# Reordering of the scalar engine's work in the unrolled attention loop: clamps, sign counts, head evacuations and normalisations

A Trainium2 kernel in raw Bass, reviewed for correctness before it was run.

## The reference

~~~python
import numpy as np
import jax
import jax.numpy as jnp
def _softmax(x, axis=-1):
    return jax.nn.softmax(x, axis=axis)
def _gelu(x):
    return jax.nn.gelu(x, approximate=True)
def _silu(x):
    return jax.nn.silu(x)
def _sigmoid(x):
    return jax.nn.sigmoid(x)
def _layernorm(x, axis=-1, eps=1e-05):
    m = jnp.mean(x, axis=axis, keepdims=True)
    v = jnp.var(x, axis=axis, keepdims=True)
    return (x - m) / jnp.sqrt(v + eps)
def _scatter_add(tgt, idx, src, axis=0):
    return tgt.at[idx].add(src)
def _segment_sum(src, seg, n):
    return jax.ops.segment_sum(src, seg, n)
kernel_name = 'mk_sandwich_d1_jaxref_r4_55cc02'
def setup_inputs(seed: int=0):
    np.random.seed(seed)
    _w = jnp.asarray
    def _L0_attn_setup():
        import jax, jax.numpy as jnp
        import numpy as np
        D_MODEL = 256
        N_HEADS = 16
        NUM_PATTERN = 32
        HEAD_DIM = D_MODEL // N_HEADS
        def sparsemax(z):
            S = z.shape[-1]
            z_sorted = -jnp.sort(-z, axis=-1)
            cum = jnp.cumsum(z_sorted, axis=-1)
            k = jnp.arange(1, S + 1, dtype=z.dtype)
            support = 1.0 + k * z_sorted > cum
            k_sup = jnp.sum(support, axis=-1, keepdims=True)
            cum_sel = jnp.take_along_axis(cum, k_sup - 1, axis=-1)
            tau = (cum_sel - 1.0) / k_sup.astype(z.dtype)
            return jnp.maximum(z - tau, 0.0)
        key = jax.random.key(seed)
        ks = jax.random.split(key, 10)
        s = 1.0 / np.sqrt(D_MODEL)
        inp = {'query': jax.random.normal(ks[0], (8, 1024, D_MODEL), dtype=jnp.float32), 'key_param': jax.random.normal(ks[1], (1, NUM_PATTERN, D_MODEL), dtype=jnp.float32), 'Wq': jax.random.normal(ks[2], (D_MODEL, N_HEADS * HEAD_DIM), dtype=jnp.float32) * s, 'bq': jnp.zeros((N_HEADS * HEAD_DIM,), dtype=jnp.float32), 'Wk': jax.random.normal(ks[3], (D_MODEL, N_HEADS * HEAD_DIM), dtype=jnp.float32) * s, 'bk': jnp.zeros((N_HEADS * HEAD_DIM,), dtype=jnp.float32), 'Wv': jax.random.normal(ks[4], (N_HEADS * HEAD_DIM, N_HEADS * HEAD_DIM), dtype=jnp.float32) * s, 'bv': jnp.zeros((N_HEADS * HEAD_DIM,), dtype=jnp.float32), 'Wo': jax.random.normal(ks[5], (N_HEADS * HEAD_DIM, D_MODEL), dtype=jnp.float32) * s, 'bo': jnp.zeros((D_MODEL,), dtype=jnp.float32)}
        return inp
    _L0_attn_in = _L0_attn_setup()
    def _L0_ffn_setup():
        import jax, jax.numpy as jnp
        import numpy as np
        B, L, D = (4, 512, 256)
        H = 16
        E = 16
        NS = 16
        S = NS // E
        F = 1024
        EPS = 1e-05
        def _layernorm(x, g, b):
            mu = jnp.mean(x, axis=-1, keepdims=True)
            var = jnp.mean(jnp.square(x - mu), axis=-1, keepdims=True)
            return (x - mu) * jax.lax.rsqrt(var + EPS) * g + b
        def _mha(q, k, v, Wq, bq, Wk, bk, Wv, bv, Wo, bo):
            Bq, Lq, Dm = q.shape
            dh = Dm // H
            qh = (q @ Wq + bq).reshape(Bq, Lq, H, dh)
            kh = (k @ Wk + bk).reshape(Bq, -1, H, dh)
            vh = (v @ Wv + bv).reshape(Bq, -1, H, dh)
            scores = jnp.einsum('bqhd,bkhd->bhqk', qh, kh) / jnp.asarray(np.sqrt(dh), q.dtype)
            attn = jax.nn.softmax(scores, axis=-1)
            out = jnp.einsum('bhqk,bkhd->bqhd', attn, vh).reshape(Bq, Lq, Dm)
            return out @ Wo + bo
        key = jax.random.key(seed)
        ks = jax.random.split(key, 32)
        s = 0.02
        d = {}
        d['x'] = jax.random.normal(ks[0], (B, L, D), jnp.float32)
        d['slot_query'] = jax.random.normal(ks[1], (1, NS, D), jnp.float32) * 0.01
        for i, nm in enumerate(['d_Wq', 'd_Wk', 'd_Wv', 'd_Wo']):
            d[nm] = jax.random.normal(ks[2 + i], (D, D), jnp.float32) * s
        for nm in ['d_bq', 'd_bk', 'd_bv', 'd_bo']:
            d[nm] = jnp.zeros((D,), jnp.float32)
        for i, nm in enumerate(['c_Wq', 'c_Wk', 'c_Wv', 'c_Wo']):
            d[nm] = jax.random.normal(ks[6 + i], (D, D), jnp.float32) * s
        for nm in ['c_bq', 'c_bk', 'c_bv', 'c_bo']:
            d[nm] = jnp.zeros((D,), jnp.float32)
        d['e_ln_g'] = jnp.ones((E, D), jnp.float32)
        d['e_ln_b'] = jnp.zeros((E, D), jnp.float32)
        d['e_W1'] = jax.random.normal(ks[10], (E, D, F), jnp.float32) * s
        d['e_b1'] = jnp.zeros((E, F), jnp.float32)
        d['e_Wg'] = jax.random.normal(ks[11], (E, D, F), jnp.float32) * s
        d['e_bg'] = jnp.zeros((E, F), jnp.float32)
        d['e_W2'] = jax.random.normal(ks[12], (E, F, D), jnp.float32) * s
        d['e_b2'] = jnp.zeros((E, D), jnp.float32)
        return d
    _L0_ffn_in = _L0_ffn_setup()
    _d = {'L0_attn_query': _L0_attn_in['query'], 'L0_attn_key_param': _L0_attn_in['key_param'], 'L0_attn_Wq': _L0_attn_in['Wq'], 'L0_attn_bq': _L0_attn_in['bq'], 'L0_attn_Wk': _L0_attn_in['Wk'], 'L0_attn_bk': _L0_attn_in['bk'], 'L0_attn_Wv': _L0_attn_in['Wv'], 'L0_attn_bv': _L0_attn_in['bv'], 'L0_attn_Wo': _L0_attn_in['Wo'], 'L0_attn_bo': _L0_attn_in['bo'], 'L0_ffn_slot_query': _L0_ffn_in['slot_query'], 'L0_ffn_d_Wq': _L0_ffn_in['d_Wq'], 'L0_ffn_d_Wk': _L0_ffn_in['d_Wk'], 'L0_ffn_d_Wv': _L0_ffn_in['d_Wv'], 'L0_ffn_d_Wo': _L0_ffn_in['d_Wo'], 'L0_ffn_d_bq': _L0_ffn_in['d_bq'], 'L0_ffn_d_bk': _L0_ffn_in['d_bk'], 'L0_ffn_d_bv': _L0_ffn_in['d_bv'], 'L0_ffn_d_bo': _L0_ffn_in['d_bo'], 'L0_ffn_c_Wq': _L0_ffn_in['c_Wq'], 'L0_ffn_c_Wk': _L0_ffn_in['c_Wk'], 'L0_ffn_c_Wv': _L0_ffn_in['c_Wv'], 'L0_ffn_c_Wo': _L0_ffn_in['c_Wo'], 'L0_ffn_c_bq': _L0_ffn_in['c_bq'], 'L0_ffn_c_bk': _L0_ffn_in['c_bk'], 'L0_ffn_c_bv': _L0_ffn_in['c_bv'], 'L0_ffn_c_bo': _L0_ffn_in['c_bo'], 'L0_ffn_e_ln_g': _L0_ffn_in['e_ln_g'], 'L0_ffn_e_ln_b': _L0_ffn_in['e_ln_b'], 'L0_ffn_e_W1': _L0_ffn_in['e_W1'], 'L0_ffn_e_b1': _L0_ffn_in['e_b1'], 'L0_ffn_e_Wg': _L0_ffn_in['e_Wg'], 'L0_ffn_e_bg': _L0_ffn_in['e_bg'], 'L0_ffn_e_W2': _L0_ffn_in['e_W2'], 'L0_ffn_e_b2': _L0_ffn_in['e_b2']}
    _x0 = _d['L0_attn_query']
    _d['L0_attn_query'] = jax.random.normal(jax.random.fold_in(jax.random.key(seed), 1), (2, 2048, 256), dtype=_x0.dtype)
    del _x0
    return _d
def reference(L0_attn_query, L0_attn_key_param, L0_attn_Wq, L0_attn_bq, L0_attn_Wk, L0_attn_bk, L0_attn_Wv, L0_attn_bv, L0_attn_Wo, L0_attn_bo, L0_ffn_slot_query, L0_ffn_d_Wq, L0_ffn_d_Wk, L0_ffn_d_Wv, L0_ffn_d_Wo, L0_ffn_d_bq, L0_ffn_d_bk, L0_ffn_d_bv, L0_ffn_d_bo, L0_ffn_c_Wq, L0_ffn_c_Wk, L0_ffn_c_Wv, L0_ffn_c_Wo, L0_ffn_c_bq, L0_ffn_c_bk, L0_ffn_c_bv, L0_ffn_c_bo, L0_ffn_e_ln_g, L0_ffn_e_ln_b, L0_ffn_e_W1, L0_ffn_e_b1, L0_ffn_e_Wg, L0_ffn_e_bg, L0_ffn_e_W2, L0_ffn_e_b2):
    def _L0_attn_ref(query, key_param, Wq, bq, Wk, bk, Wv, bv, Wo, bo):
        import jax, jax.numpy as jnp
        import numpy as np
        D_MODEL = 256
        N_HEADS = 16
        NUM_PATTERN = 32
        HEAD_DIM = D_MODEL // N_HEADS
        def sparsemax(z):
            S = z.shape[-1]
            z_sorted = -jnp.sort(-z, axis=-1)
            cum = jnp.cumsum(z_sorted, axis=-1)
            k = jnp.arange(1, S + 1, dtype=z.dtype)
            support = 1.0 + k * z_sorted > cum
            k_sup = jnp.sum(support, axis=-1, keepdims=True)
            cum_sel = jnp.take_along_axis(cum, k_sup - 1, axis=-1)
            tau = (cum_sel - 1.0) / k_sup.astype(z.dtype)
            return jnp.maximum(z - tau, 0.0)
        B, L, _ = query.shape
        S = key_param.shape[1]
        H, E = (N_HEADS, HEAD_DIM)
        D = HEAD_DIM
        k = jnp.broadcast_to(key_param, (B, S, D_MODEL))
        queries = (query @ Wq + bq).reshape(B, L, H, E)
        keys_flat = k @ Wk + bk
        values = (keys_flat @ Wv + bv).reshape(B, S, H, D)
        keys = keys_flat.reshape(B, S, H, E)
        scale = 1.0 / np.sqrt(E)
        scores = jnp.einsum('blhe,bshe->bhls', queries, keys)
        A = sparsemax(scale * scores)
        out = jnp.einsum('bhls,bshd->blhd', A, values)
        out = jnp.transpose(out, (0, 2, 1, 3)).reshape(B, L, H * D)
        return out @ Wo + bo
    def _L0_ffn_ref(x, slot_query, d_Wq, d_Wk, d_Wv, d_Wo, d_bq, d_bk, d_bv, d_bo, c_Wq, c_Wk, c_Wv, c_Wo, c_bq, c_bk, c_bv, c_bo, e_ln_g, e_ln_b, e_W1, e_b1, e_Wg, e_bg, e_W2, e_b2):
        import jax, jax.numpy as jnp
        import numpy as np
        B, L, D = (4, 512, 256)
        H = 16
        E = 16
        NS = 16
        S = NS // E
        F = 1024
        EPS = 1e-05
        def _layernorm(x, g, b):
            mu = jnp.mean(x, axis=-1, keepdims=True)
            var = jnp.mean(jnp.square(x - mu), axis=-1, keepdims=True)
            return (x - mu) * jax.lax.rsqrt(var + EPS) * g + b
        def _mha(q, k, v, Wq, bq, Wk, bk, Wv, bv, Wo, bo):
            Bq, Lq, Dm = q.shape
            dh = Dm // H
            qh = (q @ Wq + bq).reshape(Bq, Lq, H, dh)
            kh = (k @ Wk + bk).reshape(Bq, -1, H, dh)
            vh = (v @ Wv + bv).reshape(Bq, -1, H, dh)
            scores = jnp.einsum('bqhd,bkhd->bhqk', qh, kh) / jnp.asarray(np.sqrt(dh), q.dtype)
            attn = jax.nn.softmax(scores, axis=-1)
            out = jnp.einsum('bhqk,bkhd->bqhd', attn, vh).reshape(Bq, Lq, Dm)
            return out @ Wo + bo
        Bx = x.shape[0]
        q = jnp.broadcast_to(slot_query, (Bx, NS, D))
        o = q + _mha(q, x, x, d_Wq, d_bq, d_Wk, d_bk, d_Wv, d_bv, d_Wo, d_bo)
        os = o.reshape(Bx, E, S, D)
        h = _layernorm(os, e_ln_g[None, :, None, :], e_ln_b[None, :, None, :])
        u = jax.nn.silu(jnp.einsum('besd,edf->besf', h, e_W1) + e_b1[None, :, None, :])
        g = jax.nn.silu(jnp.einsum('besd,edf->besf', h, e_Wg) + e_bg[None, :, None, :])
        y = jnp.einsum('besf,efd->besd', u * g, e_W2) + e_b2[None, :, None, :]
        o = o + y.reshape(Bx, NS, D)
        out = _mha(x, o, o, c_Wq, c_bq, c_Wk, c_bk, c_Wv, c_bv, c_Wo, c_bo)
        return out
    x = L0_attn_query
    x = x + _layernorm(_L0_attn_ref(_layernorm(x, axis=-1), L0_attn_key_param, L0_attn_Wq, L0_attn_bq, L0_attn_Wk, L0_attn_bk, L0_attn_Wv, L0_attn_bv, L0_attn_Wo, L0_attn_bo), axis=-1)
    x = x + _layernorm(_L0_ffn_ref(_layernorm(x, axis=-1), L0_ffn_slot_query, L0_ffn_d_Wq, L0_ffn_d_Wk, L0_ffn_d_Wv, L0_ffn_d_Wo, L0_ffn_d_bq, L0_ffn_d_bk, L0_ffn_d_bv, L0_ffn_d_bo, L0_ffn_c_Wq, L0_ffn_c_Wk, L0_ffn_c_Wv, L0_ffn_c_Wo, L0_ffn_c_bq, L0_ffn_c_bk, L0_ffn_c_bv, L0_ffn_c_bo, L0_ffn_e_ln_g, L0_ffn_e_ln_b, L0_ffn_e_W1, L0_ffn_e_b1, L0_ffn_e_Wg, L0_ffn_e_bg, L0_ffn_e_W2, L0_ffn_e_b2), axis=-1)
    return x
_drawn_inputs = setup_inputs
def setup_inputs(seed=0):
    import zlib
    import numpy as np
    out = dict(_drawn_inputs(seed))
    spreads = {'L0_attn_bq': (0.0, 0.1),
     'L0_attn_bk': (0.0, 0.1),
     'L0_attn_bv': (0.0, 0.1),
     'L0_attn_bo': (0.0, 0.1),
     'L0_ffn_d_bq': (0.0, 0.8),
     'L0_ffn_d_bk': (0.0, 2.0),
     'L0_ffn_d_bv': (0.0, 0.37),
     'L0_ffn_d_bo': (0.0, 0.1),
     'L0_ffn_c_bq': (0.0, 0.8),
     'L0_ffn_c_bk': (0.0, 2.0),
     'L0_ffn_c_bv': (0.0, 2.0),
     'L0_ffn_c_bo': (0.0, 0.729),
     'L0_ffn_e_ln_g': (1.0, 0.6),
     'L0_ffn_e_ln_b': (0.0, 0.8),
     'L0_ffn_e_b1': (0.0, 0.8),
     'L0_ffn_e_bg': (0.0, 0.8),
     'L0_ffn_e_b2': (0.0, 0.624)}
    factors = {'L0_ffn_slot_query': 8.0,
     'L0_ffn_d_Wq': 8.0,
     'L0_ffn_d_Wk': 8.0,
     'L0_ffn_d_Wv': 8.0,
     'L0_ffn_d_Wo': 2.887,
     'L0_ffn_c_Wq': 8.0,
     'L0_ffn_c_Wk': 8.0,
     'L0_ffn_e_W1': 8.0,
     'L0_ffn_e_Wg': 8.0,
     'L0_ffn_e_W2': 8.0}
    for name, (base, spread) in spreads.items():
        noise = np.random.default_rng([zlib.crc32(name.encode()), seed]).standard_normal(out[name].shape)
        drawn = base * np.exp(spread * noise) if base else spread * noise
        out[name] = jnp.asarray(drawn.astype(out[name].dtype))
    for name, factor in factors.items():
        out[name] = (out[name] * factor).astype(out[name].dtype)
    return out
~~~

## The kernel before

This version passed the check below.

Parts that the change does not touch are left out, as marked.

~~~python
from contextlib import ExitStack
import concourse.bass as bass
from concourse import mybir
ALU = mybir.AluOpType
ACT = mybir.ActivationFunctionType
F32 = mybir.dt.float32
BF16 = mybir.dt.bfloat16
I32 = mybir.dt.int32
AX_X = mybir.AxisListType.X
P = 128
D = 256
C = D // P
NB, L = 2, 2048
NH, DH = 16, 16
NS = 32
NE, FF = 16, 1024
J = FF // P
TG = 4
GT = TG * P
NG = NB * L // GT
GB = L // GT
KT = L // P
HR = TG * NH
TOP = 8
EPS = 1e-5
FIXES = NS - TOP
EB = 3
SCALE = DH ** -0.5
def build(nc, A, out):
    with ExitStack() as ctx:
        def sb(name, shape, dt=F32):
            return ctx.enter_context(nc.sbuf_tensor(name, shape, dt))
        def sem(name):
            return ctx.enter_context(nc.semaphore(name))
        bank = [ctx.enter_context(nc.psum_tensor(f"bank{i}", [P, 512], F32)) for i in range(8)]
# ... lines 36 to 78 left out
        ABQ, ABK, ABV, DBQ, DBK, DBV, CBQ, CBK, CBV = range(9)
# ... lines 80 to 255 left out
        PREP = M_WD
        (D_GT, D_Z, D_H, D_SLOT, D_T) = range(1, 6)
        ND = D_T
        (S_G, S_GT, S_ZM, S_H, S_SLOT, S_T) = range(1, 7)
        MS = 6
        NMX = 2 * GB + 2
        CP = PREP + 2 * ND
        CS = PREP + 2 * MS
# ... lines 264 to 363 left out
                pool.tensor_tensor(rstd[:, k, :], veps[:, k, :], mhalf[:, :], ALU.pow).then_inc(root[k], 1)
                pool.wait_ge(root[k], i + 1)
                pool.tensor_tensor(shift[:, k, :], shift[:, k, :], rstd[:, k, :], ALU.mult).then_inc(rst[k], 1)
            def values(g):
                b = g // GB
                for t in range(TG):
                    if g > 0:
                        pool.wait_ge(h_ps, g * TG + (t + 1 - TG))
                    pool.tensor_tensor(bdh[:, t, :, :].rearrange("p a (j e) -> p (a j) e", e=DH),
                                       vrep[:, g * TG + t - b * NH, :].unsqueeze(1).broadcast_to([P, 16, DH]),
                                       jmask[:, :, :].rearrange("p a j -> p (a j)").unsqueeze(2).broadcast_to([P, 16, DH]),
                                       ALU.mult).then_inc(bd_ready, 1)
            def lower(i, b):
                pool.wait_ge(tau_ready, i + 1)
                z3 = scr[b][:, :, bass.ds(i * TG - b * KT, TG), :]
                pool.tensor_tensor(z3, z3, tauf[:, :].rearrange("p (h t) -> p h t", h=NH).unsqueeze(3)
                                   .broadcast_to([P, NH, TG, NS]), ALU.subtract).then_inc(lowered, 1)
            def slot_root(b):
                pool.wait_ge(smean, 2 * b + 2)
                pool.tensor_scalar(sveps[:, :], smv[:, 1:2], EPS, None, ALU.add).then_inc(srst, 1)
                pool.wait_ge(srst, 2 * b + 1)
                pool.tensor_tensor(srstd[:, :], sveps[:, :], mhalf[0:NE, 0:1], ALU.pow).then_inc(srst, 1)
            roots(0, 0)
            roots(0, 1)
            with pool.Fori(0, GB) as i:
                roots(0, i + 2)
                lower(i, 0)
            pool.wait_ge(dve_part, PREP)
            for i in range(GB, NG):
                g = i - GB
                values(g)
                if g > 0:
                    roots(1, g - 1)
                if i + 2 < NG:
                    roots(0, i + 2)
                if g > 0:
                    roots(2, g - 1)
                lower(i, 1)
            for g in range(GB, NG + 1):
                if g < NG:
                    values(g)
                roots(1, g - 1)
                roots(2, g - 1)
            slot_root(0)
            slot_root(1)
            def lay_by(it, q, first=False):
                if not first:
                    pool.wait_ge(up_ps, it * 6 + 2 * (q - 2))
                pool.tensor_copy(hcol[:, q, :, 0:NB], hidT[:, :, :, bass.ds(it * 3 + q, 1)].rearrange("p c b o -> p c (b o)"))\
                    .then_inc(hcol_ready, 1)
            pool.wait_ge(dve_part, PREP + 2 * MS)
            pool.memset(hcol, 0.0).then_inc(consts, 1)
            pool.wait_ge(consts, 15 + TOP)
            for q in range(EB):
                lay_by(0, q, first=True)
            with pool.Fori(1, NE // EB) as it:
                for q in range(EB):
                    lay_by(it, q)
            for q in range(NE % EB):
                lay_by(NE // EB, q)
            def weigh(j, q):
                pool.wait_ge(c_rs, j + 1)
                pv = prob[:, q, :, :].rearrange("p t (h e) -> p (t h) e", e=NE)
                pool.tensor_tensor(pv, pv, crs[:, :].unsqueeze(2).broadcast_to([P, HR, NE]), ALU.mult)\
                    .then_inc(c_prob, 1)
            def out_roots(j):
                hold(c_mean, j * TG + TG)
                pool.tensor_scalar(veps[:, 0, :], mv[:, 0, :, 1], EPS, None, ALU.add).then_inc(c_vare, 1)
                pool.tensor_scalar(shift[:, 0, :], mv[:, 0, :, 0], -1.0, None, ALU.mult).then_inc(c_vare, 1)
                pool.wait_ge(c_vare, j * 2 + 2)
                pool.tensor_tensor(rstd[:, 0, :], veps[:, 0, :], mhalf[:, :], ALU.pow).then_inc(c_root, 1)
                pool.wait_ge(c_root, j + 1)
                pool.tensor_tensor(shift[:, 0, :], shift[:, 0, :], rstd[:, 0, :], ALU.mult).then_inc(c_rst, 1)
            def add_stream(j, q):
                pool.wait_ge(c_norm, j * TG + TG)
                pool.tensor_tensor(co[:, q, :, :], co[:, q, :, :], x[:, bass.ds(j * TG, TG), :], ALU.add)\
                    .then_inc(c_out, 1)
            def combine(j, q):
                weigh(j, q)
                add_stream(j - 2, q)
                out_roots(j - 1)
            weigh(0, 0)
            weigh(1, 1)
            out_roots(0)
            with pool.Fori(1, NG // 2) as h:
                combine(h * 2, 0)
                combine(h * 2 + 1, 1)
            add_stream(NG - 2, 0)
            out_roots(NG - 1)
            add_stream(NG - 1, 1)
        @block.scalar
        def _(act):
            first_lot = [
                (kp, A['L0_attn_key_param'][0]), (sq[:, :], A['L0_ffn_slot_query'][0]), (b2, A['L0_ffn_e_b2']),
                (bvrow, A['L0_attn_bv'].rearrange("(o d) -> o d", o=1))]
            for v, name in enumerate(('L0_attn_bq', 'L0_attn_bk', 'L0_attn_bv', 'L0_ffn_d_bq', 'L0_ffn_d_bk',
                                      'L0_ffn_d_bv', 'L0_ffn_c_bq', 'L0_ffn_c_bk', 'L0_ffn_c_bv')):
                first_lot.append((brow[2 * v:2 * v + 2, :], A[name].rearrange("(m p) -> m p", p=P)))
            for a, name in ((0, 'L0_attn_bo'), (1, 'L0_ffn_c_bo')):
                first_lot.append((bo3[:, a, :], A[name].rearrange("(o d) -> o d", o=1).broadcast_to([3, D])))
            for w, name, form in ((aWq, 'L0_attn_Wq', "(p c) n -> p c n"), (aWk, 'L0_attn_Wk', "(p c) n -> p c n"),
                                  (aWv, 'L0_attn_Wv', "(c p) n -> p c n"), (aWo[:, :, :], 'L0_attn_Wo', "(c p) n -> p c n"),
                                  (dWq, 'L0_ffn_d_Wq', "(p c) n -> p c n"), (dWk, 'L0_ffn_d_Wk', "(p c) n -> p c n")):
                first_lot.append((w, A[name].rearrange(form, c=C)))
            assert len(first_lot) == N_W1
            for dst, src in first_lot:
                act.dma_start(dst, src).then_inc(w_in, 16)
            def scaled(k, t, dst, src):
                return act.activation(dst, src, ACT.Identity, bias=shift[:, k, t:t + 1], scale=rstd[:, k, t:t + 1])
            def norm_y(i, guard=True):
                act.wait_ge(rst[0], i + 1)
                if guard:
                    act.wait_ge(yT_ps, i)
                for t in range(TG):
                    scaled(0, t, y[:, t, :], xin[:, t, :]).then_inc(y_ready, 1)
            def put_yT(i, guard=True):
                act.wait_ge(yT_ps, i + 1)
                if guard:
                    act.wait_ge(z_ps, i * TG)
                for c in range(C):
                    act.activation(yT[:, c, :], bT[c][:, :], ACT.Copy).then_inc(yT_sb, 1)
            def put_scores(i, b, tiles):
                for t in tiles:
                    act.wait_ge(z_ps, i * TG + (t + 1))
                    act.activation(scr[b][:, :, bass.ds(i * TG + (t - b * KT), 1), :].rearrange("p h o s -> p (h o) s"),
                                   bZ[t % 2][:, :].rearrange("p (h s) -> p h s", h=NH), ACT.Copy).then_inc(z_sb, 1)
            def clamp(i):
                act.wait_ge(diff, i + 1)
                act.activation(d[:, :], d[:, :], ACT.Relu).then_inc(relued, 1)
            def signs(i, b):
                act.wait_ge(lowered, i + 1)
                act.activation(above[:, :].rearrange("p (h t s) -> p h t s", h=NH, t=TG),
                               scr[b][:, :, bass.ds(i * TG - b * KT, TG), :], ACT.Sign, bias=tiny[:, 0:1],
                               accum_out=ahead[:, bass.ds(i, 1)]).then_inc(signed, 1)
            def put_heads(g, steps=range(TG + 2)):
                for t in steps:
                    n = g * TG + t
                    if t < TG:
                        act.wait_ge(a_ps, n + 1)
                        if n >= 2:
                            act.wait_ge(h_ps, n - 1)
                        act.activation(aT[:, t % 2, :], bA[t % 2][:, :], ACT.Relu).then_inc(a_sb, 1)
                    if 1 <= t < TG + 1:
                        act.wait_ge(h_ps, n)
                        if n >= 3:
                            act.wait_ge(o_ps, n - 2)
                        act.activation(hoT[:, n % 2, :, :].rearrange("p m n -> p (m n)"), psH, ACT.Copy).then_inc(h_sb, 1)
                    if t >= 2:
                        act.wait_ge(o_ps, n - 1)
                        if t == 2 and g >= 2:
                            act.wait_ge(x_new, g - 1)
                        act.activation(o[:, g % 2, t - 2, :], psO, ACT.Copy).then_inc(o_sb, 1)
            def norm_o(g):
                act.wait_ge(rst[1], g + 1)
                for t in range(TG):
                    scaled(1, t, o[:, g % 2, t, :], o[:, g % 2, t, :]).then_inc(o_norm, 1)
            def second_norm(g):
                act.wait_ge(rst[2], g + 1)
                if g == GB:
                    act.wait_ge(g_ps, KT // 2)
                for t in range(TG):
                    scaled(2, t, yn[:, (g % GB) * TG + t, :], x[:, g * TG + t, :]).then_inc(yn_ready, 1)
            def put_norm(g):
                b, at = g // GB, (g % GB) * GT
                act.wait_ge(ynT_ps, g + 1)
                for c in range(C):
                    act.activation(ynT[:, b, c, at:at + GT], bT[c][:, :], ACT.Copy).then_inc(ynT_sb, 1)
                for m in range(2):
                    act.wait_ge(s_ps, g * 2 + (m + 1))
                    act.activation(s_all[:, m, at:at + GT], bA[m][:, :], ACT.Identity,
                                   bias=dconst[:, m:m + 1]).then_inc(s_sb, 1)
            def exponentials(b):
                for m in range(2):
                    act.wait_ge(maxed, NMX * (b + 1))
                    act.activation(s_all[:, m, :], s_all[:, m, :], ACT.Exp, bias=nmax[:, m:m + 1],
                                   accum_out=ssum[:, m:m + 1]).then_inc(exped, 1)
            def put_probabilities(b):
                for k in range(KT // 2):
                    n = b * (KT // 2) + k
                    act.wait_ge(pT_ps, n + 1)
                    if n >= 2:
                        act.wait_ge(g_ps, n - 1)
                    act.activation(pT[:, k % 2, :], bA[k % 2][:, :], ACT.Copy).then_inc(pT_sb, 1)
            norm_y(0, guard=False)
            put_yT(0, guard=False)
            norm_y(1)
            put_scores(0, 0, range(TG))
            put_yT(1)
            put_scores(1, 0, range(2))
            with act.Fori(0, GB - 2) as i:
                clamp(i)
                norm_y(i + 2)
                put_scores(i + 1, 0, range(2, TG))
                put_yT(i + 2)
                put_scores(i + 2, 0, range(2))
                signs(i, 0)
            for i in range(GB - 2, NG):
                g = i - GB
                if g >= 0:
                    put_heads(g, range(1))
                if g >= 0:
                    put_heads(g, range(1, 2))
                clamp(i)
                if g >= 0:
                    put_heads(g, range(2, 3))
                if i + 1 < NG:
                    put_scores(i + 1, (i + 1) // GB, range(2, TG))
                if g > 0:
                    norm_o(g - 1)
                if i + 2 < NG:
                    norm_y(i + 2)
                if g >= 0:
                    put_heads(g, range(3, TG + 2))
                if i + 2 < NG:
                    put_yT(i + 2)
                if g > 0:
                    second_norm(g - 1)
                if g > 0:
                    put_norm(g - 1)
                if i + 2 < NG:
                    put_scores(i + 2, (i + 2) // GB, range(2))
                signs(i, i // GB)
            for g in range(GB, NG):
                norm_o(g - 1)
                if g == GB + 1:
                    put_heads(g)
                    exponentials(0)
                    put_probabilities(0)
                second_norm(g - 1)
                if g != GB + 1:
                    put_heads(g)
                put_norm(g - 1)
            norm_o(NG - 1)
            second_norm(NG - 1)
            put_norm(NG - 1)
            exponentials(1)
            put_probabilities(1)
            with act.Fori(0, NE) as e:
                act.wait_ge(pred, e + 1)
                act.activation(gate, pre, ACT.Silu).then_inc(silued, 1)
            def exps(j, q):
                act.wait_ge(c_sub, j * 2 + 2)
                act.activation(prob[:, q, :, :], prob[:, q, :, :], ACT.Exp).then_inc(c_exp, 1)
            def outs(j, q, guard=True):
                for u in range(2):
                    act.wait_ge(c_pT_ps, j * 2 + (u + 1))
                    act.activation(cpT[:, u, :], bA[u][:, :], ACT.Copy).then_inc(c_pT_sb, 1)
                for u in range(2):
                    act.wait_ge(co_ps, j * 2 + (u + 1))
                    if guard and u == 0:
                        act.wait_ge(stored[q], (j - q) * 8)
                    act.activation(co[:, q, 2 * u:2 * u + 2, :], bank[6 + u][:, :], ACT.Copy).then_inc(co_sb, 1)
            def apply_out(j, q):
                act.wait_ge(c_rst, j + 1)
                for t in range(TG):
                    scaled(0, t, co[:, q, t, :], co[:, q, t, :]).then_inc(c_norm, 1)
            def combine(j, q):
                outs(j - 1, 1 - q)
                apply_out(j - 2, q)
                exps(j + 1, 1 - q)
            exps(0, 0)
            exps(1, 1)
            outs(0, 0, guard=False)
            exps(2, 0)
            outs(1, 1, guard=False)
            apply_out(0, 0)
            exps(3, 1)
            with act.Fori(1, NG // 2 - 1) as h:
                combine(h * 2 + 1, 1)
                combine(h * 2 + 2, 0)
            outs(NG - 2, 0)
            apply_out(NG - 3, 1)
            outs(NG - 1, 1)
            apply_out(NG - 2, 0)
            apply_out(NG - 1, 1)
        @block.tensor
        def _(pe):
            pe.wait_ge(consts, 14 + TOP)
            pe.wait_ge(w_in, 16 * N_W1)
            for c in range(C):
                pe.transpose(bank[0][:, c * NS:(c + 1) * NS], kp[:, c::C], ident[0:NS, 0:NS])
                pe.transpose(bank[0][:, 64 + c * NE:64 + (c + 1) * NE], sq[:, c::C], ident[0:NE, 0:NE])
                pe.transpose(bank[0][:, 96 + c * NE:96 + (c + 1) * NE], b2[:, c::C], ident[0:NE, 0:NE])
            pe.transpose(bank[0][:, 128:146], brow, ident[0:18, 0:18]).then_inc(pe_part, 1)
            for w, bk in ((aWq, 1), (dWk, 2)):
                for m in range(2):
                    for c in range(C):
                        mm = pe.transpose(bank[bk][:, (m * 2 + c) * P:(m * 2 + c + 1) * P], w[:, c, m * P:(m + 1) * P],
                                          ident[:, :])
                mm.then_inc(pe_part, 1)
            pe.wait_ge(dve_part, M_MISC)
            for m in range(2):
                for c in range(C):
                    pe.matmul(bank[4][:, m * NS:(m + 1) * NS], aWk[:, c, m * P:(m + 1) * P], kpT[:, c, :],
                              start=(c == 0), stop=(c == 1))
            for m in range(2):
                for c in range(C):
                    mm = pe.matmul(bank[4][:, 64 + m * NE:64 + (m + 1) * NE], dWq[:, c, m * P:(m + 1) * P], sqT[:, c, :],
                                   start=(c == 0), stop=(c == 1))
            mm.then_inc(pe_part, 1)
            pe.wait_ge(dve_part, M_KQ)
            for c in range(C):
                for m in range(2):
                    mm = pe.matmul(bank[c][:, m * 256:(m + 1) * 256], aWqT[:, m, c, :], bdK[:, m, :, :],
                                   start=True, stop=True)
            mm.then_inc(pe_part, 1)
            for m in range(2):
                mm = pe.matmul(bank[6][0:3, m * 256:(m + 1) * 256], bq3[:, 0, m, :], bdK[:, m, :, :], start=True, stop=True)
            mm.then_inc(pe_part, 1)
            for m in range(2):
                pe.matmul(bank[5][:, 0:D], aKT4[:, m, :], aWv[:, m, :], start=(m == 0), stop=False)
            pe.matmul(bank[5][:, 0:D], ones1, bvrow, start=False, stop=True).then_inc(pe_part, 1)
            for c in range(C):
                for m in range(2):
                    pe.matmul(bank[4][:, c * D + m * P:c * D + (m + 1) * P], dWkT[:, m, c, :], bdQ[:, m, :, :],
                              start=True, stop=True)
            for m in range(2):
                mm = pe.matmul(bank[7][:, m:m + 1], bdQ[:, m, :, :], bcol[:, DBK, m:m + 1], start=True, stop=True)
            mm.then_inc(pe_part, 1)
            def turn_y(i):
                pe.wait_ge(y_ready, i * TG + TG)
                if i > 0:
                    pe.wait_ge(yT_sb, 2 * i)
                for t in range(TG):
                    for c in range(C):
                        mm = pe.transpose(bT[c][:, t * P:(t + 1) * P], y[:, t, c::C], ident[:, :])
                mm.then_inc(yT_ps, 1)
            def scores_of(i, tiles):
                pe.wait_ge(yT_sb, i * 2 + 2)
                for t in tiles:
                    n = i * TG + t
                    if n >= 2:
                        pe.wait_ge(topped, n - 1)
                    pe.matmul(bZ[t % 2][:, :], ones3[:, :], zb3[:, :], start=True, stop=False)
                    for c in range(C):
                        mm = pe.matmul(bZ[t % 2][:, :], yT[:, c, t * P:(t + 1) * P], Wz[:, c, :],
                                       start=False, stop=(c == C - 1))
                    mm.then_inc(z_ps, 1)
            def heads_of(g, steps=range(TG + 2)):
                b = g // GB
                pe.wait_ge(settled, b + 1)
                if g >= 2:
                    pe.wait_ge(s_sb, 2 * (g - 1))
                w = scr[b].rearrange("p h j s -> p h (j s)")
                for t in steps:
                    n = g * TG + t
                    if t < TG:
                        if n >= 2:
                            pe.wait_ge(a_sb, n - 1)
                        for k in range(4):
                            mm = pe.transpose(bA[t % 2][:, k * P:(k + 1) * P], w[:, n - b * NH, k * P:(k + 1) * P], ident[:, :])
                        mm.then_inc(a_ps, 1)
                    if 1 <= t < TG + 1:
                        pe.wait_ge(a_sb, n)
                        pe.wait_ge(bd_ready, n)
                        if n >= 2:
                            pe.wait_ge(h_sb, n - 1)
                        for m in range(2):
                            for half in range(2):
                                mm = pe.matmul(psH[:, m * P:(m + 1) * P], bdh[:, t - 1, half, :],
                                               aT[:, (t - 1) % 2, (2 * m + half) * P:(2 * m + half + 1) * P],
                                               start=(half == 0), stop=(half == 1))
                        mm.then_inc(h_ps, 1)
                    if t >= 2:
                        pe.wait_ge(h_sb, n - 1)
                        if n >= 3:
                            pe.wait_ge(o_sb, n - 2)
                        pe.matmul(psO, ones3[:, :], ab3[:, 0:D], start=True, stop=False)
                        for m in range(2):
                            mm = pe.matmul(psO, hoT[:, (n - 1) % 2, m, :], aWo[:, m, :], start=False, stop=(m == 1))
                        mm.then_inc(o_ps, 1)
            def norm_of(g):
                b, gb = g // GB, g % GB
                pe.wait_ge(yn_ready, (g + 1) * TG)
                if g == 0:
                    pe.wait_ge(yT_sb, 2 * NG)
                else:
                    pe.wait_ge(ynT_sb, 2 * g)
                for t in range(TG):
                    for c in range(C):
                        mm = pe.transpose(bT[c][:, t * P:(t + 1) * P], yn[:, gb * TG + t, c::C], ident[:, :])
                mm.then_inc(ynT_ps, 1)
                pe.wait_ge(ynT_sb, 2 * (g + 1))
                for m in range(2):
                    if g > 0:
                        pe.wait_ge(s_sb, 2 * g)
                    for c in range(C):
                        mm = pe.matmul(bA[m][:, :], Wd[:, c, m * P:(m + 1) * P], ynT[:, b, c, gb * GT:(gb + 1) * GT],
                                       start=(c == 0), stop=(c == C - 1))
                    mm.then_inc(s_ps, 1)
            def sums(b):
                pe.wait_ge(s_sb, 2 * GB * (b + 1))
                pe.wait_ge(exped, 2 * b + 2)
                for k in range(KT // 2 + 1):
                    if k < KT // 2:
                        n = b * (KT // 2) + k
                        if n >= 2:
                            pe.wait_ge(pT_sb, n - 1)
                        for u in range(2):
                            for m in range(2):
                                mm = pe.transpose(bA[k % 2][:, (u * 2 + m) * P:(u * 2 + m + 1) * P],
                                                  s_all[:, m, (2 * k + u) * P:(2 * k + u + 1) * P], ident[:, :])
                        mm.then_inc(pT_ps, 1)
                    if k >= 1:
                        pe.wait_ge(pT_sb, b * (KT // 2) + k)
                        for u in range(2):
                            kt = 2 * (k - 1) + u
                            for m in range(2):
                                mm = pe.matmul(bZ[m][:, 0:D], pT[:, (k - 1) % 2, (u * 2 + m) * P:(u * 2 + m + 1) * P],
                                               yn[:, kt, :], start=(kt == 0), stop=(kt == KT - 1))
                        mm.then_inc(g_ps, 1)
            def to_slots(b, step):
                pe.wait_ge(dve_part, PREP + b * MS + (S_G, S_GT, S_ZM, S_H, S_SLOT)[step])
                if step == 0:
                    for c in range(C):
                        for m in range(2):
                            mm = pe.transpose(bZ[0][:, (c * 2 + m) * P:(c * 2 + m + 1) * P], gn[:, m, c::C], ident[:, :])
                elif step == 1:
                    for m in range(2):
                        for c in range(C):
                            mm = pe.matmul(bZ[1][:, m * P:(m + 1) * P], gT[:, c, m, :], dWv[:, c, m * P:(m + 1) * P],
                                           start=(c == 0), stop=(c == C - 1))
# ... lines 786 to 960 left out
        def _(v):
# ... lines 962 to 1187 left out
            NW = 7
            NSL = 8
# ... lines 1190 to 1351 left out
_INS = ['L0_attn_query', 'L0_attn_key_param', 'L0_attn_Wq', 'L0_attn_bq', 'L0_attn_Wk', 'L0_attn_bk', 'L0_attn_Wv',
# ... lines 1353 to 1356 left out
_OUTS = [((2, 2048, 256), 'float32')]
def kernel(**inputs):
# ... lines 1359 to 1364 left out
    for name in _INS:
        a = _np.ascontiguousarray(inputs[name])
        arrays[f"in_{name}_dram"] = a
        args[name] = nc.dram_tensor(f"in_{name}_dram", a.shape, _mybir.dt.from_np(a.dtype), kind="ExternalInput").ap()
    shape, dtype = _OUTS[0]
    out = nc.dram_tensor("out_0_dram", shape, _mybir.dt.from_np(_np.dtype(dtype)), kind="ExternalOutput").ap()
# ... lines 1371 to 1374 left out
~~~

## The change

The change rearranges the ScalarE stream in the unrolled part of the first phase, so that the engine stalls less on results from GpSimd and VectorE. The clamp of group `i` is issued sooner, so the threshold search can go on. The sign count of a group moves out of the end of its own trip into the middle of the next, where the lowered scores should already be there. `norm_o` and `second_norm` also move forward, and a closing `signs(NG - 1, 1)` handles the last group.

~~~diff
--- before.py
+++ after.py
@@ -560,30 +560,32 @@
             for i in range(GB - 2, NG):
                 g = i - GB
                 if g >= 0:
                     put_heads(g, range(1))
+                clamp(i)
                 if g >= 0:
                     put_heads(g, range(1, 2))
-                clamp(i)
                 if g >= 0:
                     put_heads(g, range(2, 3))
+                if i > GB - 2:
+                    signs(i - 1, (i - 1) // GB)
+                if g > 0:
+                    norm_o(g - 1)
                 if i + 1 < NG:
                     put_scores(i + 1, (i + 1) // GB, range(2, TG))
-                if g > 0:
-                    norm_o(g - 1)
                 if i + 2 < NG:
                     norm_y(i + 2)
+                if g > 0:
+                    second_norm(g - 1)
                 if g >= 0:
                     put_heads(g, range(3, TG + 2))
                 if i + 2 < NG:
                     put_yT(i + 2)
                 if g > 0:
-                    second_norm(g - 1)
-                if g > 0:
                     put_norm(g - 1)
                 if i + 2 < NG:
                     put_scores(i + 2, (i + 2) // GB, range(2))
-                signs(i, i // GB)
+            signs(NG - 1, 1)
             for g in range(GB, NG):
                 norm_o(g - 1)
                 if g == GB + 1:
                     put_heads(g)
~~~

## The check

The check is the build for the chip, then a run in the instruction-level simulator with its race detector on. The run must end, and the outputs must be finite and agree with the reference within bounds. The ways it can end:

A. it passes
B. a data race: two accesses to the same memory (SBUF, PSUM or DRAM) that nothing orders, a PSUM bank conflict among them
C. a semaphore race: a wait that different increments can meet, or an increment or clear that is not ordered with a wait and can change what the wait sees
D. deadlock or hang: instructions wait on each other for ever, whether the build finds the cycle, the simulator stops, or the run times out
E. NaN or inf turns up in an output or on the way
F. wrong values: finite, but they differ from the reference by more than the check allows
G. a read of memory that was never written or still holds another tile's data, or an access out of bounds
H. the build refuses the kernel: no space, an operand or instruction that the hardware rules do not allow, or a check of the builder such as low-precision accumulation
I. the chip stops the program with an error

## The review, before the run

Constants: NG = 8, GB = 4, TG = 4. The unrolled loop runs i = 2..7 with g = i - 4. Only ScalarE's order changes; the VectorE, GpSimd and TensorE streams stay as they were.

**Counts.** The `Fori` issues `signs(0)` and `signs(1)`. The unrolled loop now issues `signs(i - 1)` for i = 3..7, which is groups 2..6, and the tail issues group 7. That makes eight increments of `signed`, in order, with the right `scr` index: (i-1)//4 is 0 for groups 2 and 3, and 1 for groups 4 to 6. `clamp`, `put_heads`, `norm_o`, `second_norm`, `put_norm`, `norm_y`, `put_yT` and `put_scores` keep their trip counts. No semaphore total changes.

**Buffers.** `above` and `ahead` are still written by ScalarE in group order. `signs(i-1)` reads the lowered scores of its group after `act.wait_ge(lowered, i)`. Later `put_scores` calls write other group slices of `scr`. `bA`, `psH` and `psO` are still evacuated under `a_ps`, `h_ps` and `o_ps`. Nothing new in shapes, dtypes or numerics.

**Wait cycles, the least trusted place: trip i = 4, the first with heads.** ScalarE now runs these in order:
1. `put_heads(0, range(1))`, which starts with `act.wait_ge(a_ps, 1)`.
2. `clamp(4)`.
3. `put_heads(0, range(1, 2))` and `put_heads(0, range(2, 3))`.
4. `signs(3, 0)`.

`a_ps` reaches 1 only when TensorE has run the first transposes of `heads_of(0)`. That function opens with `pe.wait_ge(settled, b + 1)`, here `settled >= 1`.

`settled` counts batches, not groups. The same wait serves g = 0..3, so its first increment must stand for all four groups of batch 0 being final, group 3 included. The sign counts in `ahead` are what show whether the correction is needed. So settling batch 0 has to wait for `signed >= 4`. The settling code is among the omitted lines, but no other use of `ahead` fits.

Up to trip 3 ScalarE has issued only `signs(0)`, `signs(1)` and `signs(2)`, so `signed` stands at 3. The fourth increment is `signs(3)`, which sits behind `put_heads(0, range(1))` on the same engine. The Trainium skill's "PSUM — Partial Sum Buffer" says the ScalarE queue is strict FIFO, so it cannot overtake. The cycle is:
- ScalarE waits for `a_ps >= 1`.
- TensorE waits for `settled >= 1`.
- The settling step waits for `signed >= 4`.
- That increment is behind ScalarE's own wait.

Before the change, `signs(3, 0)` closed trip 3, ahead of any `put_heads`. For batch 1 the new order is safe: `signs(NG - 1, 1)` runs before the second loop reaches `put_heads(4)`. Only the batch 0 boundary breaks.

**Other moved waits.** `norm_o(g - 1)` now precedes `put_scores(i + 1, ...)`. It needs `rst[1]`, which comes from `roots(1, g - 1)`, and GpSimd issues that before `roots(0, i + 2)`. `second_norm(g - 1)` now precedes the last heads steps. It needs `roots(2, g - 1)`, after `roots(0, i + 2)`, which `norm_y(i + 2)` has already waited for. Whether VectorE's hidden order tolerates both moves cannot be closed from the shown lines, and a failure there would also be a hang. They first matter at g = 1, trip 5, after the cycle above.

**Races.** The moved operations keep their own waits. A hidden access to `above` or `d` ordered only by the old position of `signs` remains a small possibility.

Chances: A 6%, B 2%, C 1%, D 89%, E 0.5%, F 0.5%, G 0.5%, H 0.5%, I 0%.

Forecast: D.

## The result

The version deadlocked.

~~~text
DeadlockException: Deadlock detected!
simulate(): machine quiescent with 25 timeline(s) still parked — deadlock:
  core 0 I-1712: parked on DeviceAcquire { device: Engine { engine: PE, component: WAIT_STAGE }, role: OTHER, parts: DeviceParts { mask: 65535, mode: 0 } }
  core 0 I-1712: parked on SemWait { wait: SyncWait { sync_type: semaphore, id: 142, ant_name: Some("settled"), wait_mode: sem_ge_imm, wait_value: Some(1), wait_reg: None }, receive_overhead_ns: 29 }
  core 0 I-1713: parked on DeviceAcquire { device: Engine { engine: PE, component: WAIT_STAGE }, role: OTHER, parts: DeviceParts { mask: 65535, mode: 0 } }
  core 0 I-1714: parked on DeviceAcquire { device: Engine { engine: PE, component: WAIT_STAGE }, role: OTHER, parts: DeviceParts { mask: 65535, mode: 0 } }
  core 0 I-1715: parked on DeviceAcquire { device: Engine { engine: PE, component: WAIT_STAGE }, role: OTHER, parts: DeviceParts { mask: 65535, mode: 0 } }
  core 0 I-1716: parked on DeviceAcquire { device: Engine { engine: PE, component: WAIT_STAGE }, role: OTHER, parts: DeviceParts { mask: 65535, mode: 0 } }
  core 0 I-1717: parked on DeviceAcquire { device: Engine { engine: PE, component: WAIT_STAGE }, role: OTHER, parts: DeviceParts { mask: 65535, mode: 0 } }
  core 0 I-1718: parked on DeviceAcquire { device: Engine { engine: PE, component: WAIT_STAGE }, role: OTHER, parts: DeviceParts { mask: 65535, mode: 0 } }
  core 0 I-1719: parked on DeviceAcquire { device: Engine { engine: PE, component: WAIT_STAGE }, role: OTHER, parts: DeviceParts { mask: 65535, mode: 0 } }
  core 0 I-302: parked on SemWait { wait: SyncWait { sync_type: semaphore, id: 115, ant_name: Some("mean0"), wait_mode: sem_ge_imm, wait_value: Some(28), wait_reg: None }, receive_overhead_ns: 8 }
  core 0 I-3783: parked on SemWait { wait: SyncWait { sync_type: semaphore, id: 141, ant_name: Some("signed"), wait_mode: sem_ge_imm, wait_value: Some(4), wait_reg: None }, receive_overhead_ns: 11 }
  core 0 I-5063: parked on SemWait { wait: SyncWait { sync_type: semaphore, id: 127, ant_name: Some("y_ready"), wait_mode: sem_ge_reg, wait_value: None, wait_reg: Some("SP_tmp_74") }, receive_overhead_ns: 0 }
  core 0 I-862: parked on SemWait { wait: SyncWait { sync_type: semaphore, id: 143, ant_name: Some("a_ps"), wait_mode: sem_ge_imm, wait_value: Some(1), wait_reg: None }, receive_overhead_ns: 8 }
  core 0 I-864: parked on DeviceAcquire { device: Engine { engine: Activation, component: WAIT_STAGE }, role: OTHER, parts: DeviceParts { mask: 65535, mode: 0 } }
[cut]
~~~

## The repair

A later version passed the same check. Against the failing version:

~~~diff
--- before.py
+++ after.py
@@ -560,36 +560,38 @@
             for i in range(GB - 2, NG):
                 g = i - GB
                 if g >= 0:
                     put_heads(g, range(1))
                 clamp(i)
                 if g >= 0:
                     put_heads(g, range(1, 2))
                 if g >= 0:
                     put_heads(g, range(2, 3))
-                if i > GB - 2:
+                if i > GB - 2 and i != GB:
                     signs(i - 1, (i - 1) // GB)
                 if g > 0:
                     norm_o(g - 1)
                 if i + 1 < NG:
                     put_scores(i + 1, (i + 1) // GB, range(2, TG))
                 if i + 2 < NG:
                     norm_y(i + 2)
                 if g > 0:
                     second_norm(g - 1)
                 if g >= 0:
                     put_heads(g, range(3, TG + 2))
                 if i + 2 < NG:
                     put_yT(i + 2)
                 if g > 0:
                     put_norm(g - 1)
                 if i + 2 < NG:
                     put_scores(i + 2, (i + 2) // GB, range(2))
+                if i == GB - 1:
+                    signs(i, 0)
             signs(NG - 1, 1)
             for g in range(GB, NG):
                 norm_o(g - 1)
                 if g == GB + 1:
                     put_heads(g)
                     exponentials(0)
                     put_probabilities(0)
                 second_norm(g - 1)
                 if g != GB + 1:
~~~

## Which parts matter

Each of these was run through the same check:

- only the part of the repair at lines 569 to 569 (from `if i > GB - 2:`) of the failing version: deadlocked, as before
- only the part of the repair at lines 587 to 587 (from `signs(NG - 1, 1)`) of the failing version: failed with a data race ("RaceCondition: Single-core race (core 0) / WRITE(above) without proper synchronization with prior op WRITE(above) which is DVE instruction #536, but this WRITE is only synchronized with DVE instructions through #495. / Prior Instruction I-3926 : DVE TensorScalarPtr wait:S[signed]>=4 out=[dt.bfloat16@above_set:[[2048, 128], [1, 2048]]] in=[dt.float32@d_set:[[2048, 128], [1, 2048]], 0] op0=AluOpType.is_gt reverse0=False op1=AluOpType.bypass reverse1=False apply_transpose=False is_tensor_scalar_addr=False is_scalar_tensor_tensor=False is_tensor_tensor_scan=")

## Why

**Code order.** NG is 8 and GB is 4, so the unrolled loop runs i = 2..7 with g = i - 4. In trip i = 4, ScalarE first meets `put_heads(g, range(1))` with g = 0, whose first wait is `act.wait_ge(a_ps, n + 1)` with n = 0. Behind it stand `clamp(4)`, two more steps of heads, and only then `signs(i - 1, (i - 1) // GB)`, which is `signs(3, 0)`. So the waiter is ahead of the instruction that would release it, on one engine.

**Count.** The `Fori` over GB - 2 gives `signs(0, 0)` and `signs(1, 0)`. Trip 2 gives none, because `i > GB - 2` is false. Trip 3 gives `signs(2, 0)`. When trip 4 begins, `signed` can therefore reach at most 3.

**The cycle, from the message:**
- I-862 is parked on `a_ps` with wait value 1. Among the printed waits on `a_ps`, only the one in `put_heads` exists, and value 1 is its first step for g = 0.
- I-1712 on PE is parked on `settled` with wait value 1. That is `pe.wait_ge(settled, b + 1)` in `heads_of` for batch 0, placed ahead of the transposes that increment `a_ps`.
- I-3783 is parked on `signed` with wait value 4. The race message of a part run shows a DVE instruction with `wait:S[signed]>=4` that reads `d` and writes `above`. Its id there is I-3926, so it need not be the instruction parked here; the same semaphore and value suggest that I-3783 is also VectorE work that follows batch 0's fourth sign count.
- The fourth increment of `signed` is in `signs(3, 0)`, behind I-862.

The line that increments `settled` is left out. That it follows the wait on `signed` is inferred from the names and from the repair.

The other parked waits look like consequences. `mean0` at 28 equals 7 × 4, which fits `roots(0, 6)` on GpSimd in its trip 4. If so, `lower(3, 0)` was already issued, and only its place in the queue kept `signs(3, 0)` from running.

**The repair.** The added `if i == GB - 1: signs(i, 0)` issues group 3's count at the end of trip 3, before any `put_heads`. That breaks the cycle. The added `and i != GB` removes the count of group 3 from the middle of trip 4, so that it is not done twice.

The part runs agree that both are needed:
- With only `and i != GB`, group 3 has no sign count at all, and by the code ScalarE still stops at `a_ps`. It deadlocked.
- With only the insertion before `signs(NG - 1, 1)`, `signs(3, 0)` is issued in trip 3 and again in trip 4. The run got past the cycle to a data race on `above`. By the code, the later write is the duplicate, which waits for `lowered` but not for the VectorE instruction that reuses `above` after `signed>=4`. The message names only the prior operation, so the identity of the later one is inferred.

Together they restore one count per group, in order, and the version passed. This is a cure: the increment now precedes the wait that depends on it.

**Not the cause.** The repair keeps the earlier `clamp`, `norm_o` and `second_norm`, the delayed counts of the other groups, and the closing `signs(NG - 1, 1)`. All of these passed.

## On a chip

Yes. The cycle lies in the instruction order and the semaphore values, and the Trainium skill's "Debugging Trainium Hangs" gives an unsatisfiable set of semaphore waits as a cause of a kernel hang. ScalarE's queue is strict FIFO by the PSUM page already cited in the review, so `signs(3, 0)` could not overtake the wait on `a_ps`; no run on a chip is shown.

## The review in hindsight

The forecast and the cause were right. The deciding step was to list ScalarE's trip 4 in order and to count: "`signed` stands at 3", with the fourth increment behind `put_heads(0, range(1))`. It also saw that `settled` counts batches, so that delaying one group's count across the batch boundary differs from delaying it inside a batch.

The need for `signed >= 4` was inferred, since that code is left out; the tool's parked `signed` wait with value 4 fits it, though the line that increments `settled` is not shown. The doubt about the moved `norm_o` and `second_norm` was left open openly. The passing repair, which keeps both moves, closes it in their favour. The statement that batch 1 is safe with `signs(NG - 1, 1)` in the tail also held. No real flaw shows.

## What to carry to other kernels

When work in an in-order engine stream is delayed by one loop trip, find the trip where a new phase starts and check that no wait now stands ahead of an increment it depends on through other engines. Totals of increments can stay correct while the order closes a cycle, so count the semaphore's value at the moment of each wait. Look hardest at batch boundaries, where one wait stands for several groups. When the fix issues an operation earlier, remove its old copy too, since the duplicate here ended in a data race.
